# A change to a kernel

A Trainium2 kernel in raw Bass. Each change is traced through the code before it is run; then its result is given, and at the end why.

## The inputs

The reference program's inputs, by name, type and shape:

~~~text
x: float32 [4, 512, 128]
ctx_1024: float32 [4, 32, 128]
L0_xattn_Wq: float32 [128, 128]
L0_xattn_Wk: float32 [128, 128]
L0_xattn_Wv: float32 [128, 128]
L0_xattn_gru_wih: float32 [384, 128]
L0_xattn_gru_whh: float32 [384, 128]
L0_xattn_gru_bih: float32 [384]
L0_xattn_gru_bhh: float32 [384]
L0_xattn_slot_norm_w: float32 [128]
L0_xattn_input_norm_w: float32 [128]
L0_ffn_Wg: float32 [128, 8]
L0_ffn_W1: float32 [8, 128, 512]
L0_ffn_W2: float32 [8, 512, 128]
~~~

## The kernel

This version passes the check below. Parts that the changes do not touch are left out, as marked.

~~~python
import concourse.bass as bass
from concourse import mybir
from contextlib import ExitStack
def slot_attention_and_switch_ffn(
    nc: bass.Bass,
    x: bass.AP,
    ctx_in: bass.AP,
    Wq: bass.AP,
    Wk: bass.AP,
    Wv: bass.AP,
    wih: bass.AP,
    whh: bass.AP,
# ... lines 13 to 20 left out
):
# ... lines 22 to 27 left out
    P = 128
    B, N, D = x.shape
    M = ctx_in.shape[1]
    G3 = wih.shape[0]
    E = Wg.shape[1]
    H = W1.shape[2]
    CAP = N // E
    NG = 2
    BG = B // NG
    C = N // P
    CG = BG * C
    J = H // P
    NP = E // 2
# ... lines 41 to 47 stand in the diff
    HALVES = ITERS * NG
    EPS_RMS = 1e-6
    EPS_ATT = 1e-6
    EPS_LN = 1e-5
    SCALE = float(D) ** -0.5
    STEPS = NG * NP
    DROPPED = 1024.0
    ctx = ExitStack()
    with ctx:
        def sb(name, shape, dt=f32):
            return ctx.enter_context(nc.sbuf_tensor(name, shape, dt))
        def sem(name):
            return ctx.enter_context(nc.semaphore(name))
        def sems(name, n):
            return [sem(f"{name}{i}") for i in range(n)]
        x_tok = sb("x_tok", [P, B * C, D])
        xn_tok = sb("xn_tok", [P, B * C, D])
        xT = sb("xT", [P, B, N])
        h = sb("h", [P, B, N])
        h2 = sb("h2", [P, B, N])
        Wq_t = sb("Wq_t", [P, D])
        bias_rows = sb("bias_rows", [6, D])
        norm_rows = sb("norm_rows", [2, D])
        cols = sb("cols", [P, 8])
        half_b = sb("half_b", [P, 3])
        Wg_t = sb("Wg_t", [P, E])
        Wg_c = sb("Wg_c", [P, E])
        WkvT = sb("WkvT", [P, 2, D])
        wihT = sb("wihT", [P, G3])
        whhT = sb("whhT", [P, G3])
        PnT = sb("PnT", [P, B * M])
        kvT = sb("kvT", [P, 2, B * M])
        Msc = sb("Msc", [P, B * M])
        VW = [sb(f"VW{g}", [P, G3]) for g in range(NG)]
        W1_t = sb("W1_t", [P, E, H])
        W2_t = sb("W2_t", [P, E, J, D])
        ident = sb("ident", [P, P])
        ident_r = sb("ident_r", [P, P], f32r)
        center = sb("center", [P, P])
        mean_w = sb("mean_w", [P, M])
        fold = sb("fold", [P, P])
        tri = sb("tri", [P, P], bf16)
        ones_b = sb("ones_b", [P, P], bf16)
        slot_iota = sb("slot_iota", [P, N])
        pair_iota = sb("pair_iota", [P, NP])
        rev = sb("rev", [P, CG, E])
# ... lines 94 to 101 left out
        mse = [sb(f"mse{g}", [P, NB]) for g in range(NG)]
        rho = [sb(f"rho{g}", [P, NB]) for g in range(NG)]
        rhoT = [sb(f"rhoT{g}", [P, NH]) for g in range(NG)]
        sc = [sb(f"sc{g}", [P, NH]) for g in range(NG)]
        smax = [sb(f"smax{g}", [P, 1]) for g in range(NG)]
        nmax = [sb(f"nmax{g}", [P, 1]) for g in range(NG)]
        omax = [sb(f"omax{g}", [KG, 1]) for g in range(NG)]
        esum = [sb(f"esum{g}", [P, 1]) for g in range(NG)]
        einv = [sb(f"einv{g}", [P, 1]) for g in range(NG)]
# ... lines 111 to 113 left out
        attn = [sb(f"attn{g}", [P, NH]) for g in range(NG)]
        msT = attn
        r_b = sb("r_b", [P, B, N])
        z_b = sb("z_b", [P, B, N])
        q_b = sb("q_b", [P, B, N])
        n_b = sb("n_b", [P, B, N])
        d_b = sb("d_b", [P, B, N])
        wih_t = n_b[:, 0, 0:G3].rearrange("p (a d) -> p a d", d=D)
        whh_t = n_b[:, 1, 0:G3].rearrange("p (a d) -> p a d", d=D)
        Wk_t, Wv_t = n_b[:, 2, 0:D], n_b[:, 2, D:2 * D]
        ctx_t, ctx_n, ctx_sq = (n_b[:, 3, k * D:(k + 1) * D] for k in range(3))
        lg = sb("lg", [P, B * C, E])
        lmax = sb("lmax", [P, B * C])
        lex = sb("lex", [P, B * C, E])
        lsum = sb("lsum", [P, B * C])
        gate = sb("gate", [P, B * C])
        first = sb("first", [P, B * C, E])
        fmax = sb("fmax", [P, B * C])
        mask = sb("mask", [P, B * C, E], bf16)
        mpos = sb("mpos", [P, B * C, E])
        posr = sb("posr", [P, B * C])
        over = sb("over", [P, B * C])
        slot0 = sb("slot0", [P, B * C])
        slot = sb("slot", [P, B * C])
        slot_r = sb("slot_r", [P, B * C], f32r)
# ... lines 139 to 158 stand in the diff
        gate_bank = [ps[:, 2 * i:2 * i + 2, :] for i in range(BG)]
        RV = [a[:, :, 0:NH] for a in gate_bank]
        HV = [a[:, :, NH:N] for a in gate_bank]
# ... lines 162 to 168 stand in the diff
        disp_bank = [bank[2], bank[3], bank[0], bank[1]]
        x_bank = [bank[6], bank[7]]
        norm_bank = [ps[:, 6, :], ps[:, 7, :], ps[:, 6, :], None]
        late_x_bank = [bank[1], bank[0]]
# ... lines 173 to 192 stand in the diff
        x2T, x2P, x2st, x2mv, x2rs, x2nm, x2ln, x2c, xhi, xlv = (
# ... lines 194 to 202 stand in the diff
        def halves(a):
            return a.rearrange("p (f n) -> p f n", f=2)
        @block.sync
        def _(sp):
            def load_x(b):
                sp.dma_start(x_tok[:, b * C:(b + 1) * C, :],
                             x[b].rearrange("(c p) d -> p c d", p=P)).then_inc(x_in[b], 16)
# ... lines 210 to 213 left out
            sp.dma_start(bias_rows[0:3, :], bih.rearrange("(a d) -> a d", d=D)).then_inc(bias_in, 16)
            sp.dma_start(bias_rows[3:6, :], bhh.rearrange("(a d) -> a d", d=D)).then_inc(bias_in, 16)
# ... lines 216 to 222 left out
            for k in range(NP):
# ... lines 224 to 226 left out
            for b in range(B - 1):
                sp.wait_ge(fin, C * (b + 1))
                sp.dma_start(out[b].rearrange("(c p) d -> p c d", p=P),
                             res[:, b, :].rearrange("p (c d) -> p c d", d=D)).then_inc(out_done, 16)
            for k in range(2):
                cs = slice(2 * k, 2 * k + 2)
                sp.wait_ge(fin, C * (B - 1) + 2 * k + 2)
                sp.dma_start(out[B - 1].rearrange("(c p) d -> p c d", p=P)[:, cs, :],
                             res[:, B - 1, :].rearrange("p (c d) -> p c d", d=D)[:, cs, :]).then_inc(out_done, 16)
            sp.wait_ge(out_done, 16 * (B + 1))
        @block.gpsimd
        def _(pool):
            nc.gpsimd.memset(ident[:, :], 0.0).then_inc(pool_set, 1)
            nc.gpsimd.memset(tri[:, :], 1.0).then_inc(pool_set, 1)
            pool.wait_ge(pool_set, 2)
            nc.gpsimd.affine_select(out=ident[:, :], in_=ident[:, :], compare_op=ALU.not_equal, fill=1.0,
# ... lines 243 to 245 left out
            nc.gpsimd.iota(slot_iota[:, :], [[1, N]], base=0, channel_multiplier=0,
                           allow_small_or_imprecise_dtypes=True).then_inc(pool_set, 1)
            nc.gpsimd.iota(pair_iota[:, :], [[P, NP]], base=0, channel_multiplier=1,
                           allow_small_or_imprecise_dtypes=True).then_inc(pool_set, 1)
            nc.gpsimd.iota(rev[:, :, :], [[0, CG], [-1, E]], base=E, channel_multiplier=0,
                           allow_small_or_imprecise_dtypes=True).then_inc(pool_set, 1)
            pool.wait_ge(pool_set, 4)
            for k in range(2):
                nc.gpsimd.tensor_copy(fold[:, k * KG:(k + 1) * KG], ident[:, 0:KG]).then_inc(fold_set, 1)
            pool.wait_ge(fold_set, 2)
            for k in range(2):
                nc.gpsimd.tensor_tensor(fold[:, k * KG:(k + 1) * KG], fold[:, k * KG:(k + 1) * KG],
                                        ident[:, KG:P], ALU.add).then_inc(fold_set, 1)
            pool.wait_ge(dve_set, 3)
            pool.wait_ge(cssq, 1)
            nc.gpsimd.tensor_scalar(rho_c[:, :], ssq[:, :], 1.0 / D, EPS_RMS, ALU.mult, ALU.add).then_inc(crho, 1)
            pool.wait_ge(crho, 1)
            nc.gpsimd.tensor_tensor(rho_c[:, :], rho_c[:, :], mhalf[:, 0:1], ALU.pow).then_inc(crho, 1)
            def x_rstd(b):
                cs = slice(b * C, (b + 1) * C)
# ... lines 266 to 271 left out
            def rho_step(g, t):
                s = S[g]
                pool.wait_ge(s["msT"], t + 1)
                nc.gpsimd.tensor_scalar(mse[g][:, :], msT[g][:, :].rearrange("p (j q) -> p j q", q=SQ)[:, :, 0],
                                        1.0, EPS_RMS, ALU.mult, ALU.add).then_inc(s["mse"], 1)
                pool.wait_ge(s["mse"], t + 1)
                nc.gpsimd.tensor_tensor(rho[g][:, :], mse[g][:, :], mhalf[:, 0:NB], ALU.pow).then_inc(s["rho"], 1)
            def x2_rstd(b):
                cs = slice(b * C, (b + 1) * C)
# ... lines 281 to 285 left out
            rho_step(0, 0)
            x_rstd(3)
            for half in range(HALVES - 1):
                ot, og = divmod(half + 1, NG)
                rho_step(og, ot)
            for b in range(B):
                x2_rstd(b)
# ... lines 293 to 302 stand in the diff
            fetch_rows(0)
            fetch_rows(1)
        @block.scalar
        def _(act):
            act.dma_start(ctx_t[:, :], ctx_in.rearrange("b m d -> (b m) d")).then_inc(ctx_in_s, 16)
            act.dma_start(norm_rows[0:1, :], slot_w.rearrange("(a d) -> a d", d=D)).then_inc(norms_in, 16)
            act.dma_start(norm_rows[1:2, :], input_w.rearrange("(a d) -> a d", d=D)).then_inc(norms_in, 16)
# ... lines 310 to 312 left out
            nc.scalar.activation(ident_r[:, :], ident[:, :], ACT.Copy)
            def x_out(b):
                act.wait_ge(xTp, b + 1)
                nc.scalar.activation(xT[:, b, :], (x_bank[b] if b < 2 else late_x_bank[b - 2])[:, :],
                                     ACT.Copy).then_inc(xTc, 1)
# ... lines 318 to 320 left out
            nc.scalar.activation(WkvT[:, :, :], bank[0][:, 0:2 * P].rearrange("p (a d) -> p a d", d=D),
                                 ACT.Copy).then_inc(wtr_c, 1)
            act.wait_ge(wtr, 4)
            nc.scalar.activation(whhT[:, 0:2 * D], bank[1][:, 0:2 * D], ACT.Copy, scale=0.5)
            nc.scalar.activation(whhT[:, 2 * D:G3], bank[1][:, 2 * D:G3], ACT.Copy, scale=0.25).then_inc(wtr_c, 1)
            nc.scalar.activation(cols[:, 0:6], bank[1][:, G3:G3 + 6], ACT.Copy).then_inc(wtr_c, 1)
            act.wait_ge(kv_p, 1)
            nc.scalar.activation(kvT[:, :, :], bank[0][:, 0:2 * B * M].rearrange("p (a m) -> p a m", a=2),
                                 ACT.Copy).then_inc(kv_c, 1)
            def square(g, i, t):
                s, b = S[g], batch(g, i)
                act.wait_ge(s["h_ready"], BG * t + i + 1)
                nc.scalar.activation(h2[:, b, :], h[:, b, :], ACT.Square, scale=0.5).then_inc(s["sq"], 1)
            def first_slots(b):
                act.wait_ge(xnT, b + 1)
                if b < 3:
                    nc.scalar.activation(h[:, b, :], norm_bank[b], ACT.Copy, scale=2.0).then_inc(S[b // BG]["h_ready"], 1)
                else:
                    nc.scalar.activation(halves(h[:, b, :]), ZV[0], ACT.Copy, scale=2.0).then_inc(S[b // BG]["h_ready"], 1)
            def vw_out(g):
                act.wait_ge(vw_p, g + 1)
                nc.scalar.activation(VW[g][:, :], vw_bank[g][:, 0:G3], ACT.Copy).then_inc(vw_c, 1)
            def wih_out():
                act.wait_ge(wtr, 5)
                nc.scalar.activation(wihT[:, :], bank[2][:, 0:G3], ACT.Copy).then_inc(wtr_c, 1)
            def exps(g, t):
                s = S[g]
                act.wait_ge(s["nmax"], t + 1)
                nc.scalar.activation(ex[g][:, :], sc[g][:, :], ACT.Exp, bias=nmax[g][:, 0:1],
                                     accum_out=esum[g][:, 0:1]).then_inc(s["exp"], 1)
            def reset(g, i, t):
                s, b, k = S[g], batch(g, i), BG * t + i + 1
                act.wait_ge(s["rh"], k)
                nc.scalar.activation(halves(r_b[:, b, :]), RV[i], ACT.Tanh, bias=half_b[:, 0:1],
                                     scale=0.5).then_inc(s["tr"], 1)
            def bias_n(g, i, t):
                s, k = S[g], BG * t + i + 1
                act.wait_ge(s["hn"], k)
                nc.scalar.activation(HV[i], HV[i], ACT.Identity, bias=half_b[:, 2:3]).then_inc(s["hb"], 1)
# ... lines 360 to 365 stand in the diff
                s, b, k = S[g], batch(g, i), BG * t + i + 1
                act.wait_ge(s["xn"], k)
                nc.scalar.activation(halves(n_b[:, b, :]), HV[i], ACT.Tanh, bias=cols[:, 2:3]).then_inc(s["n"], 1)
            def x2_out(b):
                cs = slice(b * C, (b + 1) * C)
                act.wait_ge(x2P, b + 1)
                nc.scalar.activation(x2_tok[:, cs, :], back2_bank[b][:, :].rearrange("p (c d) -> p c d", d=D),
                                     ACT.Copy).then_inc(x2c, 1)
# ... lines 374 to 378 left out
            def x_high(b):
                cs = slice(b * C, (b + 1) * C)
                act.wait_ge(x2ln, (b + 1) * C)
                nc.scalar.activation(x_hi[:, cs, :], xln[:, cs, :], ACT.Copy).then_inc(xhi, 1)
            def gate_exp(g):
                cs = slice(g * CG, (g + 1) * CG)
                act.wait_ge(gl, g + 1)
                nc.scalar.activation(lex[:, cs, :], lg[:, cs, :], ACT.Exp).then_inc(lx, 1)
            def dispatched_out(b):
                act.wait_ge(xeP, b + 1)
                nc.scalar.activation(xe[:, :, b, :], disp_bank[b][:, :].rearrange("p (e c) -> p e c", c=CAP),
                                     ACT.Copy).then_inc(xeC, 1)
            def rows_out(b):
                act.wait_ge(srP, b - BG + 1)
                nc.scalar.activation(srow[:, b, :], row_bank[b % BG][:, :], ACT.Copy).then_inc(srC, 1)
# ... lines 394 to 396 left out
            wih_out()
            first_slots(0)
            square(0, 0, 0)
            first_slots(1)
            square(0, 1, 0)
            vw_out(0)
            vw_out(1)
# ... lines 404 to 411 stand in the diff
            for half in range(HALVES - 1):
                t, g = divmod(half, NG)
                ot, og = divmod(half + 1, NG)
                reset(g, 0, t)
                reset(g, 1, t)
                update(g, 1, t)
                update(g, 0, t)
                candidate(g, 0, t)
                candidate(g, 1, t)
                exps(og, ot)
# ... lines 422 to 445 left out
            def gelu(s):
                if s == 1:
                    act.wait_ge(x2T, B)
                if s >= 2:
                    act.wait_ge(yP, s - 1)
                for e in range(2):
                    act.wait_ge(hidP, 2 * s + e + 1)
                    nc.scalar.activation(hid[s % 2][:, e, :, :],
                                         hid_bank[e][:, :].rearrange("p (j s) -> p j s", j=J),
                                         ACT.Gelu_apprx_tanh).then_inc(hidC, 1)
            def y_out(s):
                act.wait_ge(yP, s + 1)
# ... lines 458 to 474 stand in the diff
            gelu(1)
            y_out(0)
            x2_norm(2)
            gelu(2)
            x_high(2)
            x2_norm(3)
            x_high(3)
# ... lines 482 to 485 left out
            dispatched_out(2)
            dispatched_out(3)
            rows_out(2)
            rows_out(3)
            gelu(4)
            for s in range(NP, STEPS):
                if s + 1 < STEPS:
# ... lines 493 to 501 stand in the diff
            v.memset(mean_w[:, :], 1.0 / D).then_inc(dve_set, 1)
            v.memset(ones_b[:, :], 1.0).then_inc(dve_set, 1)
            v.memset(mhalf[:, :], -0.5).then_inc(dve_set, 1)
            dve.wait_ge(pool_set, 4)
            v.tensor_scalar(center[:, :], ident[:, :], -1.0 / D, None, ALU.add).then_inc(dve_set, 1)
            dve.wait_ge(ctx_in_s, 16)
            v.tensor_tensor_reduce(out=ctx_sq[:, :], in0=ctx_t[:, :], in1=ctx_t[:, :], scale=1.0, scalar=0.0,
# ... lines 509 to 516 left out
            def x_norm(b):
                dve.wait_ge(xrstd, 2 * b + 2)
                for c in range(b * C, (b + 1) * C):
                    v.tensor_scalar(xn_tok[:, c, :], x_tok[:, c, :], mv[:, c, 0:1], rstd[:, c:c + 1],
                                    ALU.subtract, ALU.mult).then_inc(xnorm, 1)
# ... lines 522 to 525 left out
            v.tensor_copy(cols[:, 6:8], bank[1][:, 0:2]).then_inc(m_c, 1)
# ... lines 527 to 529 left out
            v.tensor_scalar(PnT[:, :], bank[3][:, 0:P], cols[:, 7:8], None, ALU.mult).then_inc(m_c, 1)
# ... lines 531 to 533 left out
            v.tensor_scalar(Msc[:, :], bank[3][:, 0:B * M], cols[:, 6:7], 0.5 * SCALE, ALU.mult, ALU.mult).then_inc(m_c, 1)
            v.tensor_copy(Wg_c[:, :], bank[3][:, 256:256 + E]).then_inc(m_c, 1)
            def squares(g, t):
                dve.wait_ge(S[g]["ms"], t + 1)
                v.transpose(msT[g][:, :], ms_ps).then_inc(S[g]["msT"], 1)
            def spread_rho(g, t):
                s = S[g]
                dve.wait_ge(s["rho"], t + 1)
                v.transpose(rhoT[g][:, :].rearrange("p (j q) -> p j q", q=SQ),
                            rho[g][:, :].unsqueeze(2).broadcast_to([P, NB, SQ])).then_inc(s["rhoT"], 1)
# ... lines 544 to 549 stand in the diff
                    dve.wait_ge(S[1]["tz"], BG * t)
                v.tensor_tensor_reduce(out=sc[g][:, :], in0=sc_ps, in1=rhoT[g][:, :], scale=1.0,
                                       scalar=-3.0e38, op0=ALU.mult, op1=ALU.max,
                                       accum_out=smax[g][:, 0:1]).then_inc(s["smax"], 1)
            def maxima(g, t):
                s = S[g]
                dve.wait_ge(s["smax"], t + 1)
                v.tensor_scalar(omax[g][:, :], smax[g][KG:P, :], -1.0, None, ALU.mult).then_inc(s["omax"], 1)
                dve.wait_ge(s["omax"], t + 1)
                v.scalar_tensor_tensor(out=nmax[g][0:KG, :], in0=smax[g][0:KG, :], scalar=-1.0, in1=omax[g][:, :],
                                       op0=ALU.mult, op1=ALU.min).then_inc(s["fmx"], 1)
                dve.wait_ge(s["fmx"], t + 1)
                v.tensor_copy(nmax[g][KG:P, :], nmax[g][0:KG, :]).then_inc(s["nmax"], 1)
            def softmax_scale(g, t):
                s = S[g]
                dve.wait_ge(s["fold"], t + 1)
                v.reciprocal(einv[g][:, :], sum_ps).then_inc(s["einv"], 1)
            def inv_denominators(g, t):
                s = S[g]
                dve.wait_ge(s["den"], t + 1)
                v.transpose(msT[g][:, :], den_ps).then_inc(s["denT"], 1)
                dve.wait_ge(s["denT"], t + 1)
                v.tensor_scalar(denc[g][:, :], msT[g][:, :].rearrange("p (j q) -> p j q", q=SQ)[:, :, 0],
# ... lines 573 to 575 left out
            def spread_inv(g, t):
                s = S[g]
                dve.wait_ge(s["deni"], t + 1)
                v.transpose(rhoT[g][:, :].rearrange("p (j q) -> p j q", q=SQ),
                            deni[g][:, :].unsqueeze(2).broadcast_to([P, NB, SQ])).then_inc(s["rdT"], 1)
            def attention(g, t):
                s = S[g]
                dve.wait_ge(s["rdT"], t + 1)
                v.scalar_tensor_tensor(out=attn[g][:, :], in0=ex[g][:, :], scalar=einv[g][:, 0:1],
                                       in1=rhoT[g][:, :], op0=ALU.mult, op1=ALU.mult).then_inc(s["attn"], 1)
            def reset_hn(g, i, t):
                s, b, k = S[g], batch(g, i), BG * t + i + 1
                dve.wait_ge(s["tr"], k)
# ... lines 589 to 591 left out
            def kept_slots(g, i, t):
                s, b, k = S[g], batch(g, i), BG * t + i + 1
                dve.wait_ge(s["tz"], BG * t + BG - i)
                v.scalar_tensor_tensor(out=d_b[:, b, :], in0=z_b[:, b, :], scalar=1.0, in1=h[:, b, :],
# ... lines 596 to 602 left out
            def new_slots(g, i, t):
# ... lines 604 to 606 left out
                v.scalar_tensor_tensor(out=h[:, b, :], in0=d_b[:, b, :], scalar=0.5, in1=n_b[:, b, :],
                                       op0=ALU.mult, op1=ALU.subtract).then_inc(s["h_ready"], 1)
            def final_x(b):
                g, i = b // BG, b % BG
                dve.wait_ge(xTc, b + 1)
                dve.wait_ge(S[g]["h_ready"], BG * ITERS + i + 1)
# ... lines 613 to 627 left out
            def x2_shift(b):
                cs = slice(b * C, (b + 1) * C)
# ... lines 630 to 632 left out
            def x_low(b):
                cs = slice(b * C, (b + 1) * C)
                dve.wait_ge(xhi, b + 1)
                v.tensor_tensor(x_lo[:, cs, :], xln[:, cs, :], x_hi[:, cs, :].bitcast(f32),
                                ALU.subtract).then_inc(xlv, 1)
            def wide(a, cs):
                return a[:, cs].unsqueeze(2).broadcast_to([P, cs.stop - cs.start, E])
            def choices(g):
                return choice_bank[g][:, 0:CG * E].rearrange("p (c e) -> p c e", e=E)
            def choose(g):
                cs = slice(g * CG, (g + 1) * CG)
# ... lines 644 to 646 left out
                v.tensor_tensor(lg[:, cs, :], choices(g), wide(lmax, cs), ALU.subtract).then_inc(dl, 1)
# ... lines 648 to 654 left out
            def place(g):
                cs = slice(g * CG, (g + 1) * CG)
# ... lines 657 to 661 left out
                v.tensor_scalar(over[:, cs], posr[:, cs], float(CAP), DROPPED, ALU.is_ge, ALU.mult).then_inc(pl, 1)
                v.scalar_tensor_tensor(out=slot0[:, cs], in0=fmax[:, cs], scalar=-float(CAP), in1=posr[:, cs],
                                       op0=ALU.mult, op1=ALU.add).then_inc(pl, 1)
                dve.wait_ge(pl, 6 * g + 4)
                v.scalar_tensor_tensor(out=slot[:, cs], in0=slot0[:, cs], scalar=float(CAP * E), in1=over[:, cs],
# ... lines 667 to 669 left out
            def dispatch_hot(b):
                if b >= 2:
                    dve.wait_ge(xeP, b - 1)
                for c in range(C):
                    v.tensor_scalar(disp[:, b % 2, c, :], slot_iota[:, :], slot[:, b * C + c:b * C + c + 1], None,
                                    ALU.is_equal).then_inc(dsp, 1)
            def scale_logits(g):
                cs = slice(g * CG, (g + 1) * CG)
                dve.wait_ge(x2rs, 2 * BG * (g + 1))
                v.tensor_tensor(lg[:, cs, :], lg[:, cs, :], wide(rstd, cs), ALU.mult).then_inc(gl, 1)
            def gates(g):
                cs = slice(g * CG, (g + 1) * CG)
# ... lines 682 to 699 left out
            for half in range(HALVES - 1):
                t, g = divmod(half, NG)
                ot, og = divmod(half + 1, NG)
# ... lines 703 to 740 left out
            final_x(2)
            new_slots(g, 1, t)
            final_x(3)
            gates(0)
            def combine_hot(s):
                g, k = divmod(s, NP)
                if k >= 2:
# ... lines 748 to 778 stand in the diff
            source_rows(1)
            x2_stats(2)
            x2_stats(3)
            choose(1)
            x2_shift(2)
            x2_shift(3)
            place(1)
            dispatch_hot(2)
            x_low(2)
            dispatch_hot(3)
            x_low(3)
# ... lines 790 to 804 stand in the diff
            gated_out(3)
        @block.tensor
        def _(pe):
            mm = nc.tensor.matmul
            tr = nc.tensor.transpose
            def keep_clock(n, to=2):
                for _ in range(n):
                    mm(bank[to][:, 0:N], ones_b[:, :], ones_b[:, 0:1].broadcast_to([P, N]), start=True, stop=True)
# ... lines 813 to 815 left out
            def x_T(b):
# ... lines 817 to 819 left out
                to = x_bank[b] if b < 2 else late_x_bank[b - 2]
                for c in range(C):
                    last = tr(to[:, c * P:(c + 1) * P], x_tok[:, b * C + c, :], ident[:, :])
                last.then_inc(xTp, 1)
            def norm_T(b):
                if b < 2:
                    pe.wait_ge(xTc, b + 1)
                if b == 2:
                    pe.wait_ge(S[0]["h_ready"], 1)
                if b == 3:
                    pe.wait_ge(S[0]["smax"], 1)
                pe.wait_ge(xnorm, (b + 1) * C)
                for c in range(C):
                    to = norm_bank[b][:, c * P:(c + 1) * P] if b < 3 else ZV[0][:, c // 2, c % 2 * P:(c % 2 + 1) * P]
                    last = tr(to, xn_tok[:, b * C + c, :], ident[:, :])
                last.then_inc(xnT, 1)
# ... lines 836 to 838 left out
            tr(bank[1][:, 0:2], norm_rows[:, :], ident[0:2, 0:2]).then_inc(wtr, 1)
            pe.wait_ge(cnorm, 1)
            tr(bank[3][:, 0:P], ctx_n[:, :], ident[:, :]).then_inc(wtr, 1)
# ... lines 842 to 844 left out
            tr(bank[0][:, 0:P], Wk_t[:, :], ident[:, :])
            tr(bank[0][:, P:2 * P], Wv_t[:, :], ident[:, :]).then_inc(wtr, 1)
# ... lines 847 to 849 left out
            for a in range(3):
                tr(bank[1][:, a * P:(a + 1) * P], whh_t[:, a, :], ident[:, :])
            tr(bank[1][:, G3:G3 + 6], bias_rows[:, :], ident[0:6, 0:6]).then_inc(wtr, 1)
# ... lines 853 to 855 left out
            mm(bank[0][:, 0:B * M], WkvT[:, 0, :], PnT[:, :], start=True, stop=True)
            mm(bank[0][:, B * M:2 * B * M], WkvT[:, 1, :], PnT[:, :], start=True, stop=True).then_inc(kv_p, 1)
            pe.wait_ge(wih_in, 16)
            for a in range(3):
                last = tr(bank[2][:, a * P:(a + 1) * P], wih_t[:, a, :], ident[:, :])
            last.then_inc(wtr, 1)
# ... lines 862 to 865 left out
            mm(bank[3][:, 0:B * M], Wq_t[:, :], kvT[:, 0, :], start=True, stop=True)
            mm(bank[3][:, 256:256 + E], center[:, :], Wg_t[:, :], start=True, stop=True).then_inc(m_p, 1)
            norm_T(0)
            def v_wih(g):
# ... lines 870 to 873 left out
                for hf, i in HS:
                    b, p = batch(g, i), hf * KG + i * M
                    last = mm(vw_bank[g][p:p + M, 0:G3], kvT[:, 1, b * M:(b + 1) * M], wihT[:, :],
                              start=True, stop=True)
                last.then_inc(vw_p, 1)
            def scores(g, t):
                s = S[g]
                pe.wait_ge(s["h_ready"], BG * (t + 1))
                if t == 0 and g == 1:
# ... lines 883 to 890 stand in the diff
                if t == 0 and g == 1:
                    pe.wait_ge(S[0]["msT"], 1)
                for hf, i in HS:
                    b, p = batch(g, i), hf * KG + i * M
                    last = mm(ms_ps[p:p + M, :], mean_w[:, :], h2[:, b, hf * NH:(hf + 1) * NH],
                              start=True, stop=True)
                last.then_inc(s["ms"], 1)
            def exp_sums(g, t):
                s = S[g]
# ... lines 900 to 906 stand in the diff
                pe.wait_ge(s["einv"], t + 1)
                for k in range(P // M):
                    rows = slice(k * M, (k + 1) * M)
                    last = mm(den_ps[rows, :], einv[g][rows, 0:1].broadcast_to([M, M]), ex[g][rows, :],
                              start=False, stop=True, skip_group_check=True)
                last.then_inc(s["den"], 1)
            def gate_free(g, i, t):
                if g == 1:
                    pe.wait_ge(S[0]["n"], BG * t + i + 1)
                elif t > 0:
                    pe.wait_ge(S[1]["n"], BG * (t - 1) + i + 1)
            def slots_r(g, i, t):
                s, b = S[g], batch(g, i)
                gate_free(g, i, t)
                pe.wait_ge(s["h_ready"], BG * t + i + 1)
                for hf in range(2):
                    mm(RV[i][:, hf, :], whhT[:, 0:P], h[:, b, hf * NH:(hf + 1) * NH], start=True, stop=False,
                       skip_group_check=True)
            def slots_n(g, i, t):
                s, b = S[g], batch(g, i)
                for hf in range(2):
                    last = mm(HV[i][:, hf, :], whhT[:, 2 * P:3 * P], h[:, b, hf * NH:(hf + 1) * NH], start=False,
                              stop=False, skip_group_check=True)
                last.then_inc(s["hn"], 1)
            def slots_z(g, i, t, parts=(0, 1)):
                s, b = S[g], batch(g, i)
                if i == 0:
                    if g == 0:
                        pe.wait_ge(S[1]["msT"], t + 1)
                    elif t + 1 < ITERS:
                        pe.wait_ge(S[0]["msT"], t + 2)
                elif g == 1:
                    pe.wait_ge(S[0]["tz"], BG * t + 1)
                elif t > 0:
                    pe.wait_ge(S[1]["tz"], BG * (t - 1) + 1)
                else:
                    pe.wait_ge(S[1]["h_ready"], 1)
                for hf in parts:
                    mm(ZV[i][:, hf, :], whhT[:, P:2 * P], h[:, b, hf * NH:(hf + 1) * NH], start=True, stop=False,
                       skip_group_check=True)
            def attn_gate(g, i, gate, to):
                b = batch(g, i)
                for hf in range(2):
                    p = hf * KG + i * M
                    last = mm(to[:, hf, :], VW[g][p:p + M, gate * P:(gate + 1) * P], attn[g][p:p + M, :],
                              start=False, stop=True, skip_group_check=True)
                return last
# ... lines 954 to 965 left out
            def x2_back(b):
# ... lines 967 to 969 left out
                for c in range(C):
                    last = tr(back2_bank[b][:, c * P:(c + 1) * P], xT[:, b, c * P:(c + 1) * P], ident[:, :])
                last.then_inc(x2P, 1)
            def logits(b):
# ... lines 974 to 978 left out
                for c in range(C):
                    last = mm(choice_bank[g][:, (i * C + c) * E:(i * C + c + 1) * E], xT[:, b, c * P:(c + 1) * P],
                              Wg_c[:, :], start=True, stop=True)
                last.then_inc(lgP, 1)
            def positions(g):
                pe.wait_ge(mk, g + 1)
                to = choice_bank[g][:, 0:CG * E].rearrange("p (b c) -> p b c", b=BG)
                of = mask[:, g * CG:(g + 1) * CG, :].rearrange("p (b c) e -> p b (c e)", b=BG)
                for k in range(1, C):
                    mm(to[:, :, k * E:C * E], ones_b[:, :], of[:, :, 0:(C - k) * E], start=(k == 1),
                       stop=False, skip_group_check=True)
                mm(to, tri[:, :], of, start=False, stop=True, skip_group_check=True).then_inc(posP, 1)
            def slot_rows(b):
# ... lines 992 to 994 left out
                for c in range(C):
                    last = mm(row_bank[b % BG][:, c * P:(c + 1) * P],
                              slot_r[:, b * C + c:b * C + c + 1].broadcast_to([P, P]),
                              ident_r[:, :], start=True, stop=True)
                last.then_inc(srP, 1)
            def dispatch(b):
# ... lines 1001 to 1004 left out
                for part in (x_hi, x_lo):
                    pe.wait_ge(xhi if part is x_hi else xlv, b + 1)
                    for c in range(C):
                        if part is x_hi:
                            pe.wait_ge(dsp, b * C + c + 1)
                        last = mm(disp_bank[b][:, :], part[:, b * C + c, :], disp[:, b % 2, c, :],
                                  start=(c == 0 and part is x_hi), stop=(c == C - 1 and part is x_lo))
                last.then_inc(xeP, 1)
            norm_T(1)
            v_wih(0)
            v_wih(1)
            pe.wait_ge(m_c, 3)
            scores(0, 0)
            mean_squares(0, 0)
            slots_r(0, 0, 0)
            slots_n(0, 0, 0)
            norm_T(2)
            pe.wait_ge(vw_c, NG)
# ... lines 1023 to 1034 stand in the diff
                ot, og = divmod(half + 1, NG)
# ... lines 1036 to 1041 stand in the diff
                slots_r(og, 1, ot)
                exp_sums(og, ot)
                slots_n(og, 0, ot)
                denominators(og, ot)
                slots_n(og, 1, ot)
                if t + 1 < ITERS:
                    scores(g, t + 1)
                    mean_squares(g, t + 1)
            t, g = ITERS - 1, NG - 1
            attn_r(g, t)
            slots_z(g, 0, t)
# ... lines 1053 to 1060 left out
            keep_clock(2, to=7)
            positions(0)
            keep_clock(12, to=7)
            dispatch(0)
            dispatch(1)
            def up(s):
                g, k = divmod(s, NP)
                for e in range(2):
                    ex_ = 2 * k + e
                    n = 2 * s + e
                    if n >= 2:
                        pe.wait_ge(hidC, n - 1)
                    rhs = xe[:, ex_, BG * g:BG * (g + 1), :].rearrange("p b c -> p (b c)")
                    for j in range(J):
                        last = mm(hid_bank[e][:, j * BG * CAP:(j + 1) * BG * CAP],
                                  W1_t[:, ex_, j * P:(j + 1) * P], rhs, start=True, stop=True)
                    last.then_inc(hidP, 1)
            def down(s):
                k = s % NP
                pe.wait_ge(hidC, 2 * (s + 1))
                if s >= NP + 2:
                    pe.wait_ge(yl, s - NP - 1)
                elif s >= 2:
                    pe.wait_ge(ysb, s - 1)
                for i in range(BG):
                    for j in range(J):
                        for e in range(2):
                            last = mm(y_bank[s % 2][e * CAP:(e + 1) * CAP, i * D:(i + 1) * D],
                                      hid[s % 2][:, e, j, i * CAP:(i + 1) * CAP], W2_t[:, 2 * k + e, j, :],
                                      start=(j == 0), stop=(j == J - 1))
                last.then_inc(yP, 1)
            def combine(s):
                g, k = divmod(s, NP)
# ... lines 1094 to 1111 stand in the diff
            pe.wait_ge(xeC, BG)
            up(0)
            x2_back(3)
            up(1)
            logits(2)
            logits(3)
            down(0)
            positions(1)
# ... lines 1120 to 1128 left out
            pe.wait_ge(xeC, B)
            up(4)
            up(5)
            down(4)
            up(6)
            down(5)
            combine(4)
            up(7)
            down(6)
            combine(5)
# ... lines 1139 to 1146 stand in the diff
def kernel(**inputs):
    import numpy as _np
    import concourse.bacc as _bacc
    from concourse import mybir as _mybir
    from concourse.bass_utils import run_bass_kernel_spmd as _run
    nc = _bacc.Bacc("TRN2", target_bir_lowering=False, num_devices=1)
    arrays, args = {}, []
    for name in _INS:
# ... lines 1155 to 1162 left out
~~~

## The check

Each version is built for the chip and then run in the instruction-level simulator with its race detector on. The run must end, and the outputs must be finite and agree with the reference within bounds. A version can fail by a data race, a semaphore race, a deadlock, NaN or inf, wrong values, a read of memory that it has not written, or a refusal by the build. The simulator fills memory that was never written with NaN and refuses most reads of bytes that still belong to an earlier tile.

## Change 1, to the kernel above

~~~diff
--- before.py
+++ after.py
@@ -41,7 +41,6 @@
     KG = BG * M
     NH = N // 2
     HS = [(hf, i) for hf in range(2) for i in range(BG)]
-    SLOT_HALF = [slice(0, NH), slice(NH, N)]
     SQ = 32
     NB = NH // SQ
     ITERS = 3
@@ -139,20 +138,18 @@
         x_hi = sb("x_hi", [P, B * C, D], f32r)
         x_lo = sb("x_lo", [P, B * C, D], f32r)
         disp = sb("disp", [P, 2, C, N], f32r)
-        comb = [sb(f"comb{k}", [P, B, N], f32r) for k in range(2)]
+        comb = [sb(f"comb{k}", [P, BG, N]) for k in range(2)]
         y_sb = sb("y_sb", [P, NP, BG, D])
         y_tok = sb("y_tok", [P, CG, D])
         row_of = sb("row_of", [P, CG], mybir.dt.uint32)
         y_rows = nc.dram_tensor("y_rows", [BG * E * CAP, D], f32)
-        y_hi = sb("y_hi", [P, 2, B, D], f32r)
-        y_lo = sb("y_lo", [P, 2, B, D], f32r)
+        y_late = sb("y_late", [P, 2, BG, D])
         x2_tok = xn_tok
         xln = x_tok
         srow = q_b
         hid = [a[:, 0:BG, :].rearrange("p b n -> p (b n)").rearrange("p (e j s) -> p e j s", e=2, j=J)
                for a in (r_b, z_b)]
         xe = h2[:, :, :].rearrange("p b n -> p (b n)").rearrange("p (e b c) -> p e b c", e=E, b=B)
-        oT = d_b
         res = h
         ps = ctx.enter_context(nc.psum_tensor("ps", [P, 8, N], f32))
         bank = [ps[:, i, :] for i in range(8)]
@@ -162,7 +159,7 @@
         ZV = [ps[:, 2 * (BG + i):2 * (BG + i) + 2, 0:NH] for i in range(BG)]
         sc_ps, ms_ps = bank[4][:, NH:N], bank[5][:, NH:N]
         sum_ps, den_ps = bank[6][:, NH:NH + 1], bank[7][:, NH:N]
-        acc_bank = [bank[4], bank[5]]
+        acc_bank = [[bank[4], bank[5]], [bank[0], bank[1]]]
         back2_bank = [bank[4], bank[5], bank[0], bank[1]]
         choice_bank = [bank[6], bank[0]]
         row_bank = [bank[4], bank[5]]
@@ -173,20 +170,19 @@
         vw_bank = [bank[2], bank[3]]
         hid_bank = [bank[2], bank[3]]
         y_bank = [bank[6], bank[7]]
-        back_bank = [[bank[2], bank[3]], [bank[0], bank[1]]]
         x_in = sems("x_in", B)
         ctx_in_s, wkv_in, wq_in, wih_in, whh_in = (sem(n) for n in ("ctx_ld", "wkv_ld", "wq_ld", "wih_ld", "whh_ld"))
         norms_in, bias_in, wg_in = sem("norms_ld"), sem("bias_ld"), sem("wg_ld")
         w1_in, w2_in = sem("w1_ld"), sem("w2_ld")
         out_done = sem("out_done")
         ysb, y_put, idx, y_zero = (sem(n) for n in ("ysb", "y_put", "idx", "y_zero"))
-        y_got = sems("y_got", BG)
+        y_got = sems("y_got", CG)
         pool_set, dve_set, fold_set = (sem(n) for n in ("pool_set", "dve_set", "fold_set"))
         xstat, xmv, xrstd, xnorm, xnT, hinit, xTp, xTc = (
             sem(n) for n in ("xstat", "xmv", "xrstd", "xnorm", "xnT", "hinit", "xTp", "xTc"))
         cssq, crho, cnorm, wtr, wtr_c, kv_p, kv_c, m_p, m_c, vw_p, vw_c, hb_set = (
             sem(n) for n in ("cssq", "crho", "cnorm", "wtr", "wtr_c", "kv_p", "kv_c", "m_p", "m_c", "vw_p", "vw_c", "hb_set"))
-        names = ["h_ready", "sq", "ms", "msT", "mse", "rho", "rhoT", "smax", "nmax", "exp", "einv",
+        names = ["h_ready", "sq", "scP", "ms", "msT", "mse", "rho", "rhoT", "smax", "nmax", "exp", "einv",
                  "den", "denT", "denc", "deni", "rdT", "attn", "omax", "fmx", "fold",
                  "rh", "xn", "zp", "tr", "hn", "hb", "q", "tz", "zh", "n", "c"]
         S = [{k: sem(f"{k}_{'AB'[g]}") for k in names} for g in range(NG)]
@@ -194,9 +190,9 @@
             sem(n) for n in ("x2T", "x2P", "x2st", "x2mv", "x2rs", "x2nm", "x2ln", "x2c", "xhi", "xlv"))
         lgP, lmx, dl, gl, lx, ls, gt, fi, fm, mk, posP, pl = (
             sem(n) for n in ("lgP", "lmx", "dl", "gl", "lx", "ls", "gt", "fi", "fm", "mk", "posP", "pl"))
-        dsp, xeP, xeC, srP, srC, cmb, hidP, hidC, yP, yh, yl, accP, accD, oTs, backP, fin = (
-            sem(n) for n in ("dsp", "xeP", "xeC", "srP", "srC", "cmb", "hidP", "hidC", "yP", "yh", "yl",
-                             "accP", "accD", "oTs", "backP", "fin"))
+        dsp, xeP, xeC, srP, srC, cmb, hidP, hidC, yP, yl, accP, accD, fin = (
+            sem(n) for n in ("dsp", "xeP", "xeC", "srP", "srC", "cmb", "hidP", "hidC", "yP", "yl",
+                             "accP", "accD", "fin"))
         block = ctx.enter_context(nc.Block())
         def batch(g, i):
             return BG * g + i
@@ -293,10 +289,12 @@
             nc.gpsimd.memset(y_tok[:, :, :], 0.0).then_inc(y_zero, 1)
             def fetch_rows(b):
                 for n in range(b * C, (b + 1) * C):
+                    if n >= 2:
+                        pool.wait_ge(y_got[n - 2], 16)
                     nc.gpsimd.indirect_dma_start(
                         out=y_tok[:, n, :], out_offset=None, in_=y_rows.ap(),
                         in_offset=bass.IndirectOffsetOnAxis(ap=row_of[:, n:n + 1], axis=0),
-                        bounds_check=BG * E * CAP - 1, oob_is_err=False).then_inc(y_got[b], 16)
+                        bounds_check=BG * E * CAP - 1, oob_is_err=False).then_inc(y_got[n], 16)
             pool.wait_ge(y_zero, 1)
             pool.wait_ge(idx, BG)
             pool.wait_ge(y_put, 16 * NP)
@@ -360,6 +358,8 @@
             def update(g, i, t):
                 s, b, k = S[g], batch(g, i), BG * t + BG - i
                 act.wait_ge(s["zp"], k)
+                if (g, i, t) == (0, 0, 0):
+                    act.wait_ge(S[1]["scP"], 1)
                 nc.scalar.activation(halves(z_b[:, b, :]), ZV[i], ACT.Tanh, bias=half_b[:, 1:2],
                                      scale=0.5).then_inc(s["tz"], 1)
             def candidate(g, i, t):
@@ -404,8 +404,8 @@
             act.wait_ge(hb_set, 3)
             bias_n(0, 0, 0)
             first_slots(2)
+            exps(0, 0)
             bias_n(0, 1, 0)
-            exps(0, 0)
             square(1, 0, 0)
             first_slots(3)
             square(1, 1, 0)
@@ -458,17 +458,13 @@
                 nc.scalar.activation(y_sb[:, s, :, :],
                                      y_bank[s % 2][:, 0:BG * D].rearrange("p (b d) -> p b d", d=D),
                                      ACT.Copy).then_inc(ysb, 1)
-            def y_high(s):
+            def y_late_out(s):
                 act.wait_ge(yP, s + 1)
                 if s >= NP + 2:
                     act.wait_ge(accP, s - NP - 1)
-                nc.scalar.activation(y_hi[:, s % 2, 0:BG, :],
+                nc.scalar.activation(y_late[:, s % 2, :, :],
                                      y_bank[s % 2][:, 0:BG * D].rearrange("p (b d) -> p b d", d=D),
-                                     ACT.Copy).then_inc(yh, 1)
-            def summed_out(b):
-                act.wait_ge(accD, b - BG + 1)
-                for cs in SLOT_HALF:
-                    nc.scalar.activation(oT[:, b, cs], acc_bank[b % BG][:, cs], ACT.Copy).then_inc(oTs, 1)
+                                     ACT.Copy).then_inc(yl, 1)
             x2_out(2)
             gelu(0)
             x2_out(3)
@@ -493,9 +489,7 @@
                     gelu(s + 1)
                 else:
                     gate_exp(1)
-                y_high(s)
-            summed_out(2)
-            summed_out(3)
+                y_late_out(s)
         @block.vector
         def _(dve):
             v = nc.vector
@@ -544,6 +538,7 @@
             def scaled_scores(g, t):
                 s = S[g]
                 dve.wait_ge(s["rhoT"], t + 1)
+                dve.wait_ge(s["scP"], t + 1)
                 if g == 1:
                     dve.wait_ge(S[0]["tz"], BG * (t + 1))
                 elif t > 0:
@@ -748,31 +743,24 @@
                     dve.wait_ge(accP, k - 1)
                 for b in range(BG * g, BG * (g + 1)):
                     dve.wait_ge(srC, b - BG + 1)
-                    v.tensor_scalar(comb[s % 2][:, b, :], srow[:, b, :], pair_iota[:, k:k + 1], None,
+                    v.tensor_scalar(comb[s % 2][:, b - BG, :], srow[:, b, :], pair_iota[:, k:k + 1], None,
                                     ALU.is_equal).then_inc(cmb, 1)
-            def y_low(s):
-                dve.wait_ge(yh, s - NP + 1)
-                if s >= NP + 2:
-                    dve.wait_ge(accP, s - NP - 1)
-                v.tensor_tensor(y_lo[:, s % 2, 0:BG, :],
-                                y_bank[s % 2][:, 0:BG * D].rearrange("p (b d) -> p b d", d=D),
-                                y_hi[:, s % 2, 0:BG, :].bitcast(f32), ALU.subtract).then_inc(yl, 1)
             def source_rows(i):
                 cs = slice(i * C, (i + 1) * C)
                 dve.wait_ge(pl, 5)
                 v.tensor_scalar(row_of[:, cs], slot[:, cs], float(i * E * CAP), None, ALU.add).then_inc(idx, 1)
             def gated_rows(b):
-                dve.wait_ge(y_got[b], 16 * C)
                 for n in range(b * C, (b + 1) * C):
                     c = n - b * C
+                    dve.wait_ge(y_got[n], 16)
                     v.scalar_tensor_tensor(out=res[:, b, c * D:(c + 1) * D], in0=y_tok[:, n, :],
                                            scalar=gate[:, n:n + 1], in1=x2_tok[:, n, :],
                                            op0=ALU.mult, op1=ALU.add).then_inc(fin, 1)
             def gated_out(b):
                 for c in range(C):
                     n = b * C + c
-                    dve.wait_ge(backP, 2 * ((n - BG * C) // 2) + 2)
-                    v.scalar_tensor_tensor(out=res[:, b, c * D:(c + 1) * D], in0=back_bank[b - BG][c // 2][:, c % 2 * D:(c % 2 + 1) * D],
+                    dve.wait_ge(accD, (n - BG * C) // 2 + 1)
+                    v.scalar_tensor_tensor(out=res[:, b, c * D:(c + 1) * D], in0=acc_bank[b - BG][c // 2][:, c % 2 * D:(c % 2 + 1) * D],
                                            scalar=gate[:, n:n + 1], in1=x2_tok[:, n, :],
                                            op0=ALU.mult, op1=ALU.add).then_inc(fin, 1)
             source_rows(0)
@@ -790,15 +778,11 @@
             scale_logits(1)
             combine_hot(4)
             combine_hot(5)
-            y_low(4)
-            y_low(5)
             combine_hot(6)
             dve.wait_ge(gt, 1)
             gated_rows(0)
-            y_low(6)
             combine_hot(7)
             gated_rows(1)
-            y_low(7)
             gates(1)
             dve.wait_ge(gt, 2)
             gated_out(2)
@@ -883,8 +867,9 @@
                     pe.wait_ge(S[0]["smax"], 1)
                 for hf, i in HS:
                     b, p = batch(g, i), hf * KG + i * M
-                    mm(sc_ps[p:p + M, :], Msc[:, b * M:(b + 1) * M], h[:, b, hf * NH:(hf + 1) * NH],
-                       start=True, stop=True)
+                    last = mm(sc_ps[p:p + M, :], Msc[:, b * M:(b + 1) * M], h[:, b, hf * NH:(hf + 1) * NH],
+                              start=True, stop=True)
+                last.then_inc(s["scP"], 1)
             def mean_squares(g, t):
                 s = S[g]
                 pe.wait_ge(s["sq"], BG * (t + 1))
@@ -900,7 +885,7 @@
                 pe.wait_ge(s["exp"], t + 1)
                 if t == 0 and g == 0:
                     pe.wait_ge(S[1]["h_ready"], 1)
-                mm(sum_ps, fold[:, :], esum[g][:, 0:1], start=False, stop=True,
+                mm(sum_ps, fold[:, :], esum[g][:, 0:1], start=(g == 0 and t == 0), stop=True,
                    skip_group_check=True).then_inc(s["fold"], 1)
             def denominators(g, t):
                 s = S[g]
@@ -1023,12 +1008,11 @@
             slots_r(0, 1, 0)
             slots_n(0, 1, 0)
             pe.wait_ge(fold_set, 4)
+            slots_z(0, 1, 0, (1,))
+            exp_sums(0, 0)
+            norm_T(3)
+            denominators(0, 0)
             slots_z(0, 1, 0, (0,))
-            exp_sums(0, 0)
-            slots_z(0, 1, 0, (1,))
-            denominators(0, 0)
-            norm_T(3)
-            scores(1, 0)
             mean_squares(1, 0)
             for half in range(HALVES - 1):
                 t, g = divmod(half, NG)
@@ -1036,6 +1020,8 @@
                 attn_r(g, t)
                 slots_z(g, 0, t)
                 attn_z(g, t)
+                if half == 0:
+                    scores(1, 0)
                 attn_n(g, t)
                 slots_z(og, 1, ot)
                 slots_r(og, 0, ot)
@@ -1094,18 +1080,14 @@
                 pe.wait_ge(yl, k + 1)
                 for i in range(BG):
                     pe.wait_ge(cmb, BG * k + i + 1)
-                    for part in (y_hi, y_lo):
-                        last = mm(acc_bank[i][:, :], part[:, s % 2, i, :], comb[s % 2][:, BG * g + i, :],
-                                  start=(k == 0 and part is y_hi), stop=(k == NP - 1 and part is y_lo))
-                    if k == NP - 1:
-                        last.then_inc(accD, 1)
-                    elif i == BG - 1:
-                        last.then_inc(accP, 1)
-            def back(b):
-                for c in range(C):
-                    pe.wait_ge(oTs, 2 * (b - BG) + c // 2 + 1)
-                    to = back_bank[b - BG][c // 2][:, c % 2 * P:(c % 2 + 1) * P]
-                    tr(to, oT[:, b, c * P:(c + 1) * P], ident[:, :]).then_inc(backP, 1)
+                    for c in range(C):
+                        last = mm(acc_bank[i][c // 2][:, c % 2 * D:(c % 2 + 1) * D], comb[s % 2][:, i, c * P:(c + 1) * P],
+                                  y_late[:, s % 2, i, :], start=(k == 0 and c % 2 == 0), stop=(k == NP - 1),
+                                  skip_group_check=True)
+                        if k == NP - 1 and c % 2 == 1:
+                            last.then_inc(accD, 1)
+                if k < NP - 1:
+                    last.then_inc(accP, 1)
             pe.wait_ge(w1_in, 16)
             pe.wait_ge(w2_in, 16)
             x2_back(2)
@@ -1139,8 +1121,6 @@
             down(7)
             combine(6)
             combine(7)
-            back(2)
-            back(3)
 _INS = ["x", "ctx_1024", "L0_xattn_Wq", "L0_xattn_Wk", "L0_xattn_Wv", "L0_xattn_gru_wih", "L0_xattn_gru_whh",
         "L0_xattn_gru_bih", "L0_xattn_gru_bhh", "L0_xattn_slot_norm_w", "L0_xattn_input_norm_w",
         "L0_ffn_Wg", "L0_ffn_W1", "L0_ffn_W2"]
~~~

### Trace

**Step 1. Inventory, in diff order.**
- Constants: `SLOT_HALF` goes.
- Buffers: `comb` becomes f32 `[P, BG, N]` ×2; `y_hi`/`y_lo` become f32 `y_late [P, 2, BG, D]`; `oT` goes.
- Banks: `acc_bank` becomes `[[4,5],[0,1]]`; `back_bank` goes.
- Semaphores: `y_got` has CG entries; `scP` is new per group; `yh`, `oTs`, `backP` go.
- Pool: `fetch_rows` waits `y_got[n - 2]` and increments `y_got[n]`.
- Scalar: `update(0,0,0)` waits `S[1]["scP"]`; `exps(0, 0)` moves before `bias_n(0, 1, 0)`; `y_late_out` replaces `y_high`; `summed_out` goes.
- Vector: `scaled_scores` waits `scP`; `combine_hot` indexes `b - BG`; `y_low` goes; `gated_rows` waits per n; `gated_out` waits `accD`.
- Tensor: `scores` increments `scP`; the first `exp_sums` has start=True; the prologue is reordered; `scores(1, 0)` moves into half 0 after `attn_z`; `combine` writes token-major; `back` goes.

**Step 2. Sizes and semaphores.** With P=128, N=512 and C=4, `B * M` fills 128 columns, so M=32, KG=64. `comb` falls from 16384 to 8192 bytes per partition, and the y buffers shrink too. Per-group names number 32, so 64; the others listed number 85; 149 in all.

**Step 3. `fetch_rows`.** n=0,1 issue freely, n=2 waits `y_got[0]`≥16, n=7 waits `y_got[5]`. Each of the eight semaphores gets one increment of 16, and `gated_rows` waits 16 on that same n. No in-flight DMAs share a count. Pool waits only on earlier DMAs, so there is no cycle.

**Step 4. `combine` operands and layout.** lhsT is `comb[s % 2][:, i, c*P:(c+1)*P]`, [128 slots, 128 tokens]; rhs is `y_late[:, s % 2, i, :]`, [128 slots, 128]. The result is [token, d], which is what `gated_out` reads at `acc_bank[b - BG][c // 2]`, columns `c % 2 * D`. Both inputs are f32. `combine_hot` is used here for s=4..7, so b is 2,3 and the index 0,1 fits.

**Step 5. Written-bits in the accumulators.** At k=0, c=0 has start=True and clears bank 4 on all quadrants; c=1 has start=False onto clear bits and overwrites. c=2 clears bank 5, c=3 overwrites. i=1 repeats this in banks 0 and 1. For k=1..3 everything accumulates. Does anything start in these banks between? The printed tail runs `up` (2,3), `down` (6,7) and `combine` only. Nothing clears them.

**Step 6. Earlier users of banks 4, 5, 0, 1.** `combine(4)`, i=0, now writes bank 5 after only `cmb`≥1, which proves `srC`≥1. Can `rows_out(3)` still be reading bank 5? `combine(4)` also waits `yl`≥1, incremented by `y_late_out(4)`, which follows `rows_out(3)` and `gelu(4)` on the scalar queue. The Trainium skill's page "PSUM — Partial Sum Buffer" calls that queue strict FIFO, and the increment fires on completion. Bank 5 is free. Banks 0 and 1 last held dispatch 2 and 3, read before `pe.wait_ge(xeC, B)`.

**Step 7. Tail counts.** `accP` gets one each from s=4,5,6; `y_late_out(6)` waits 1 and (7) waits 2, matching the readers of slots 0 and 1. `combine_hot(6)` and (7) wait 1 and 2. `down(6)` waits `yl`≥1 and (7) `yl`≥2, and only scalar reads the y banks now. `accD` reaches 1,2,3,4 in `combine(7)`; `gated_out` wants 1,1,2,2,3,3,4,4. Each increment follows the last write to its bank, so vector reads bank 4 while the tensor engine writes bank 5.

**Step 8. Tail deadlock.** Scalar runs gelu5, y4, gelu6, y5, gelu7, y6, gate_exp(1), y7. y6 needs `combine(4)` and `down(6)`; `combine(4)` needs y4 and combine_hot(4). `up(7)` comes before `down(6)`, so gelu7 is fed. `gate_exp(1)` needs `scale_logits(1)`, before combine_hot(4). No loop closes.

**Step 9. First softmax sum.** `slots_z(0,1,0,(1,))` waits `S[1]["h_ready"]`≥1 and clears bank 7. `exp_sums(0,0)` starts in bank 6 with start=True and overwrites. `denominators` adds with start=False onto bank 7's cleared upper half. Then `slots_z(0,1,0,(0,))` writes bank 6. Could that meet the vector read of `sum_ps`? `denominators` already waited `einv`≥1, so the read is over. Later sums follow `slots_z(og,1,ot)`, which clears banks 6 and 7 again.

**Step 10. `norm_T(3)` before `denominators`.** It writes the lower halves of banks 4 and 5 after `S[0]["smax"]`≥1, which proves both `sc_ps` and `ms_ps` were read. It also waits `xnorm`≥16. If vector issued `x_norm(3)` after `inv_denominators(0,0)`, a cycle would form, because that waits `den`. The vector order there is left out. Pool gives `x_rstd(3)` right after `rho_step(0, 0)`, so the data is ready early; the position itself stays unseen.

**Step 11. Scalar order.** `exps(0,0)` waits `nmax`, fed from `scores(0,0)` and `mean_squares(0,0)`, both issued earlier on the tensor queue. `bias_n(0,1,0)` is needed only by later reset work. `first_slots(3)` needs `norm_T(3)`, after `exp_sums`, which needs `exps`: forward only.

**Step 12. Moved `scores(1, 0)`.** `mean_squares(1,0)` waits `sq`≥2, hence after `first_slots(3)` read bank 5. `slots_z(0,0,0)` waits `S[1]["msT"]`≥1 before touching banks 4 and 5. `attn_z` then finishes its adds, and only afterwards does `scores(1,0)` clear bank 4's bits; the z data stays. Scalar's read of ZV[0] in bank 4 could collide with that write; `act.wait_ge(S[1]["scP"], 1)` holds it. `update(0,1,0)` reads banks 6,7. `scores(1,0)` needs only h_ready and smax, so the wait is satisfiable.

**Step 13. Vector side.** `scaled_scores(1,0)` waits `scP`≥1 and `tz`≥2, so it follows both scalar reads. It already depended on `attn_z` through `tz`, so the later scores cannot create a new cycle. `scores` runs once per (g,t), so `scP` equals t+1. `slots_z(1,0,0)` waits `S[0]["msT"]`≥2, later than these reads.

**Step 14. Weighing.** No fault shows in printed lines. The riskiest new access is `scores(1, 0)` in bank 4 beside the z gate read, closed by the `scP` wait in `update`. The residual risk is a deadlock through the unseen position of `x_norm(3)`. The forecast is a pass.

Verdict before the run: it passes the check (chance of passing: 85 in 100).

### Result

The version passed the check. It also gave the right result on a Trainium2 chip.

## Why change 1 passed

A near version failed with a data race:

~~~text
PsumBankConflict: PSUM bank conflict (core 0): DVE READ(ps) and the earlier PE WRITE(ps) both use PSUM bank 4, partitions 0-31, and nothing orders them: the earlier instruction is PE instruction #601 and engine DVE is only synchronized with PE instructions through #598.
Prior Instruction I-1873 :  PE Matmult out=[dt.float32@ps_set+2432:[[4096, 128], [1, 128]]] in=[dt.float32@y_late_set+256:[[512, 128], [1, 128]], dt.float32@comb1_set+384:[[1024, 128], [1, 128]]] start_tensor_calc=False stop_tensor_calc=True tile_size=(128, 128) tile_position=(0, 0)  update:S[accD]++1
[cut]
~~~

From that version to this one:

~~~diff
--- before.py
+++ after.py
@@ -160,5 +160,5 @@
         sc_ps, ms_ps = bank[4][:, NH:N], bank[5][:, NH:N]
         sum_ps, den_ps = bank[6][:, NH:NH + 1], bank[7][:, NH:N]
-        acc_bank = [bank[4], bank[5]]
+        acc_bank = [[bank[4], bank[5]], [bank[0], bank[1]]]
         back2_bank = [bank[4], bank[5], bank[0], bank[1]]
         choice_bank = [bank[6], bank[0]]
@@ -760,6 +760,6 @@
                 for c in range(C):
                     n = b * C + c
-                    dve.wait_ge(accD, n - BG * C + 1)
-                    v.scalar_tensor_tensor(out=res[:, b, c * D:(c + 1) * D], in0=acc_bank[b - BG][:, c * D:(c + 1) * D],
+                    dve.wait_ge(accD, (n - BG * C) // 2 + 1)
+                    v.scalar_tensor_tensor(out=res[:, b, c * D:(c + 1) * D], in0=acc_bank[b - BG][c // 2][:, c % 2 * D:(c % 2 + 1) * D],
                                            scalar=gate[:, n:n + 1], in1=x2_tok[:, n, :],
                                            op0=ALU.mult, op1=ALU.add).then_inc(fin, 1)
@@ -1082,8 +1082,8 @@
                     pe.wait_ge(cmb, BG * k + i + 1)
                     for c in range(C):
-                        last = mm(acc_bank[i][:, c * D:(c + 1) * D], comb[s % 2][:, i, c * P:(c + 1) * P],
-                                  y_late[:, s % 2, i, :], start=(k == 0 and c == 0), stop=(k == NP - 1),
+                        last = mm(acc_bank[i][c // 2][:, c % 2 * D:(c % 2 + 1) * D], comb[s % 2][:, i, c * P:(c + 1) * P],
+                                  y_late[:, s % 2, i, :], start=(k == 0 and c % 2 == 0), stop=(k == NP - 1),
                                   skip_group_check=True)
-                        if k == NP - 1:
+                        if k == NP - 1 and c % 2 == 1:
                             last.then_inc(accD, 1)
                 if k < NP - 1:
~~~

The easiest break is the tail, where vector reads the accumulators while `combine(7)` is still writing. PSUM is guarded by bank and quadrant, not by address: this comes from the Trainium skill's "PSUM — Partial Sum Buffer" page, and the message enforces it.

In the near version one batch's four token chunks shared a bank, and `last.then_inc(accD, 1)` ran at every c. The blamed write, PE #601, goes to `ps_set+2432`, which is 4·512 + 384: bank 4, c=3. Its operands `y_late_set+256` and `comb1_set+384`, with the `accD` update, make it s=7, i=0. DVE was synchronized only through #598, three earlier, so c=0. The wait on chunk 0 let vector read bank 4 while chunks 1 to 3 were still to be written. The vector read is likely the c=0 one; the message does not name its columns.

Here chunks 0 and 1 go to one bank and 2 and 3 to another: `acc_bank = [[bank[4], bank[5]], [bank[0], bank[1]]]`. The increment comes only at `if k == NP - 1 and c % 2 == 1:`, after the bank's last write. `dve.wait_ge(accD, (n - BG * C) // 2 + 1)` then asks for 1,1,2,2,3,3,4,4. The start at `c % 2 == 0` clears each bank once at k=0, so the second bank also begins fresh.

The trace in hindsight. The forecast was right. Step 7 decided it: "Each increment follows the last write to its bank" is the property the near version lacks. Step 5 closes the matching start flags. Recounted and correct: 32 names per group, 85 others, 149 semaphores; `accD` 1 to 4.

One wording in step 9 is wrong: on the cleared upper half of bank 7 the first `denominators` matmuls, with start=False, overwrite and do not add, as step 5 says of clear bits. Step 3's "Pool waits only on earlier DMAs" holds for the added wait; before the calls Pool also waits on `y_zero` and `idx`.

Step 10 left the vector position of `x_norm(3)` open, and the pass settles that no deadlock follows. Step 11's "needed only by later reset work" rests on left-out waits on `hb`. Step 12's order after `attn_z` rests on its left-out body. The chip run gave the right result.

To carry over. When a matmul accumulator is handed to another engine chunk by chunk, check that each increment the reader waits for follows the last write to the reader's bank and quadrant, not just to the chunk, unless the later writes wait for the reader, and that among accumulation groups open at once in one bank and quadrant the start flag falls once, on the first matmul, or on none where VectorE has first set the region to 0.
